# Starting credits for the counting semaphores of the dense-product pipeline (transpose, multiply, copy-out, store), with the first chunk of the first product pass peeled

A Trainium2 kernel in raw Bass, reviewed for correctness before it was run.

## The reference

~~~python
import numpy as np
import jax
import jax.numpy as jnp
def _softmax(x, axis=-1):
    return jax.nn.softmax(x, axis=axis)
def _gelu(x):
    return jax.nn.gelu(x, approximate=True)
def _silu(x):
    return jax.nn.silu(x)
def _sigmoid(x):
    return jax.nn.sigmoid(x)
def _layernorm(x, axis=-1, eps=1e-05):
    m = jnp.mean(x, axis=axis, keepdims=True)
    v = jnp.var(x, axis=axis, keepdims=True)
    return (x - m) / jnp.sqrt(v + eps)
def _scatter_add(tgt, idx, src, axis=0):
    return tgt.at[idx].add(src)
def _segment_sum(src, seg, n):
    return jax.ops.segment_sum(src, seg, n)
kernel_name = 'mk_gnn_resnorm_d2_gnn_r16_66db2a'
def setup_inputs(seed: int=0):
    np.random.seed(seed)
    _w = jnp.asarray
    def _rec_inputs():
        import jax
        import jax.numpy as jnp
        _gk = jax.random.key(seed)
        x = -0.0003713 + 1 * jax.random.normal(jax.random.fold_in(_gk, 1), (3125, 256), jnp.float32)
        src = jax.random.randint(jax.random.fold_in(_gk, 2), (100000,), 0, 3125, jnp.int32)
        dst = jnp.minimum((3125 * jax.random.uniform(jax.random.fold_in(_gk, 3), (100000,)) ** 2.0).astype(jnp.int32), 49999)
        _o = jnp.argsort(dst, stable=True)
        src = src[_o]
        dst = dst[_o]
        edge_type_4 = jax.random.randint(jax.random.fold_in(_gk, 12), (100000,), 0, 4, jnp.int32)
        return (x, src, dst, edge_type_4)
    x, src, dst, edge_type_4 = _rec_inputs()
    def _L0_gnn_setup():
        import jax, jax.numpy as jnp
        import numpy as np
        N_NODES = 3125
        key = jax.random.key(seed)
        k1, k2, k3 = jax.random.split(key, 3)
        x = jax.random.normal(k1, (N_NODES, 256), dtype=jnp.float32)
        W = jax.random.normal(k2, (256, 256), dtype=jnp.float32) * (1.0 / np.sqrt(256))
        edge_index = jax.random.randint(k3, (2, 100000), 0, N_NODES, dtype=jnp.int64)
        return {'x': x, 'W': W, 'edge_index': edge_index}
    _L0_gnn_all = _L0_gnn_setup()
    _L0_gnn_in = {k: v for k, v in _L0_gnn_all.items() if k in ('W',)}
    del _L0_gnn_all
    def _L1_gnn_setup():
        import jax, jax.numpy as jnp
        import numpy as np
        N_NODES = 3125
        N_EDGES = 50000
        DIM = 256
        DEPTH = 4
        N_REL = 4
        EPS = 1e-05
        def _rgcn_layer(X, W, root, bias, gamma, beta, src, dst, etype, inv_deg):
            h = jnp.einsum('ni,rio->rno', X, W)
            msg = h[etype, src] * inv_deg[:, None]
            agg = jax.ops.segment_sum(msg, dst, num_segments=X.shape[0])
            out = agg + X @ root + bias
            mu = jnp.mean(out, axis=-1, keepdims=True)
            var = jnp.mean(jnp.square(out - mu), axis=-1, keepdims=True)
            out = (out - mu) * jax.lax.rsqrt(var + EPS) * gamma + beta
            out = jax.nn.elu(out)
            return out + X
        key = jax.random.key(seed)
        ks = jax.random.split(key, 8)
        scale = 1.0 / np.sqrt(DIM)
        return {'node_embedding': jax.random.normal(ks[0], (N_NODES, DIM), jnp.float32), 'weights': jax.random.normal(ks[1], (DEPTH, N_REL, DIM, DIM), jnp.float32) * scale, 'roots': jax.random.normal(ks[2], (DEPTH, DIM, DIM), jnp.float32) * scale, 'biases': jax.random.normal(ks[3], (DEPTH, DIM), jnp.float32) * 0.01, 'ln_gamma': jnp.ones((DEPTH, DIM), jnp.float32), 'ln_beta': jnp.zeros((DEPTH, DIM), jnp.float32), 'edge_index': jax.random.randint(ks[4], (2, N_EDGES), 0, N_NODES, jnp.int32), 'edge_type': jax.random.randint(ks[5], (N_EDGES,), 0, N_REL, jnp.int32)}
    _L1_gnn_all = _L1_gnn_setup()
    _L1_gnn_in = {k: v for k, v in _L1_gnn_all.items() if k in ('weights', 'roots', 'biases', 'ln_gamma', 'ln_beta')}
    del _L1_gnn_all
    return {'x': x, 'src': src, 'dst': dst, 'edge_type_4': edge_type_4, 'L0_gnn_W': _L0_gnn_in['W'], 'L1_gnn_weights': _L1_gnn_in['weights'], 'L1_gnn_roots': _L1_gnn_in['roots'], 'L1_gnn_biases': _L1_gnn_in['biases'], 'L1_gnn_ln_gamma': _L1_gnn_in['ln_gamma'], 'L1_gnn_ln_beta': _L1_gnn_in['ln_beta']}
def reference(x, src, dst, edge_type_4, L0_gnn_W, L1_gnn_weights, L1_gnn_roots, L1_gnn_biases, L1_gnn_ln_gamma, L1_gnn_ln_beta):
    import jax
    import jax.numpy as jnp
    def _L0_gnn_ref(x, W, edge_index):
        import jax, jax.numpy as jnp
        import numpy as np
        N_NODES = 3125
        N = x.shape[0]
        src, dst = (edge_index[0], edge_index[1])
        h = x @ W
        deg = jax.ops.segment_sum(jnp.ones_like(dst, dtype=h.dtype), dst, num_segments=N)
        deg_inv_sqrt = jnp.where(deg > 0, jax.lax.rsqrt(jnp.maximum(deg, 1)), 0.0)
        norm = deg_inv_sqrt[src] * deg_inv_sqrt[dst]
        msgs = h[src] * norm[:, None]
        out = jax.ops.segment_sum(msgs, dst, num_segments=N)
        return out
    def _L1_gnn_ref(node_embedding, weights, roots, biases, ln_gamma, ln_beta, edge_index, edge_type):
        import jax, jax.numpy as jnp
        import numpy as np
        N_NODES = 3125
        N_EDGES = 50000
        DIM = 256
        DEPTH = 4
        N_REL = 4
        EPS = 1e-05
        def _rgcn_layer(X, W, root, bias, gamma, beta, src, dst, etype, inv_deg):
            h = jnp.einsum('ni,rio->rno', X, W)
            msg = h[etype, src] * inv_deg[:, None]
            agg = jax.ops.segment_sum(msg, dst, num_segments=X.shape[0])
            out = agg + X @ root + bias
            mu = jnp.mean(out, axis=-1, keepdims=True)
            var = jnp.mean(jnp.square(out - mu), axis=-1, keepdims=True)
            out = (out - mu) * jax.lax.rsqrt(var + EPS) * gamma + beta
            out = jax.nn.elu(out)
            return out + X
        src, dst = (edge_index[0], edge_index[1])
        cnt = jnp.zeros((node_embedding.shape[0], N_REL), node_embedding.dtype)
        cnt = cnt.at[dst, edge_type].add(1.0)
        inv_deg = 1.0 / jnp.maximum(cnt[dst, edge_type], 1.0)
        X = node_embedding
        for l in range(DEPTH):
            X = _rgcn_layer(X, weights[l], roots[l], biases[l], ln_gamma[l], ln_beta[l], src, dst, edge_type, inv_deg)
        return X
    edge_index = jnp.stack([src, dst])
    x = _layernorm(x + _L0_gnn_ref(x, L0_gnn_W, edge_index), axis=-1)
    x = _layernorm(x + _L1_gnn_ref(x, L1_gnn_weights, L1_gnn_roots, L1_gnn_biases, L1_gnn_ln_gamma, L1_gnn_ln_beta, edge_index, edge_type_4), axis=-1)
    return x
_drawn_inputs = setup_inputs
def setup_inputs(seed=0):
    import zlib
    import numpy as np
    out = dict(_drawn_inputs(seed))
    spreads = {'L1_gnn_ln_gamma': (1.0, 0.2), 'L1_gnn_ln_beta': (0.0, 0.1)}
    factors = {'L1_gnn_biases': 8.0}
    for name, (base, spread) in spreads.items():
        noise = np.random.default_rng([zlib.crc32(name.encode()), seed]).standard_normal(out[name].shape)
        drawn = base * np.exp(spread * noise) if base else spread * noise
        out[name] = jnp.asarray(drawn.astype(out[name].dtype))
    for name, factor in factors.items():
        out[name] = (out[name] * factor).astype(out[name].dtype)
    return out
~~~

## The kernel before

This version passed the check below.

~~~python
import concourse.bass as bass
from concourse import mybir
from contextlib import ExitStack
def build_program(nc, x, src, dst, etype, w0, weights, roots, biases, gammas, betas, out,
                  h0_table, h_table, inv_dram):
    f32, f16, i32 = mybir.dt.float32, mybir.dt.float16, mybir.dt.int32
    ALU = mybir.AluOpType
    ACT = mybir.ActivationFunctionType
    AXX = mybir.AxisListType.X
    N, D = x.shape
    E = src.shape[0]
    L, R = weights.shape[0], weights.shape[1]
    P = 128
    NW = -(-N // P)
    TAIL = N - (NW - 1) * P
    NPAD = NW * P
    KT = D // P
    EP = 125
    EC = E // EP
    assert EP * EC == E
    NT = (E + NW * (P - 1)) // P
    HALF = 13
    BODY = 2 * HALF
    NG = NT // BODY
    assert NG * BODY == NT
    MT = NT + HALF
    RING = HALF
    NPS = 4
    SR, SU = 4, 8
    HB = NT // 2
    assert HB * 2 == NT and HB <= 512 and EC % SU == 0
    CW = 5
    NC = NW // CW
    CD = CW * D
    EPS = 1e-5
    LOWBITS = 9
    LOW = 1 << LOWBITS
    ctx = ExitStack()
    with ctx:
        def sb(name, shape, dt=f32):
            return ctx.enter_context(nc.sbuf_tensor(name, shape, dt))
        def sem(name):
            return ctx.enter_context(nc.semaphore(name))
        ident = sb("ident", [P, P])
        ones = sb("ones", [P, P])
        before = sb("before", [EP, EP])
        iota = sb("iota", [P, R * P])
        iota16 = sb("iota16", [P, NT], f16)
        zeros16 = sb("zeros16", [P, 512], f16)
        g_src = sb("g_src", [P, NT], i32)
        g_rel = sb("g_rel", [P, NT], i32)
        node = sb("node", [P, MT])
        key = sb("key", [P, NT])
        weight = sb("weight", [P, MT])
        win_f = sb("win_f", [P, NT])
        win_i = sb("win_i", [1, NT], i32)
        dis = sb("dis", [P, NW])
        X = sb("X", [P, NW * D])
        arena = sb("arena", [P, 12800 + 6400])
        X1 = arena[:, 0:NW * D]
        expo = arena[:, 6400:6400 + CD]
        acc = arena[:, 12800:12800 + NW * D]
        inv_b = arena[:, 0:R * NPAD]
        msg = sb("msg", [P, RING, D])
        idx = sb("idx", [P, BODY], i32)
        emat = sb("emat", [P, BODY, P])
        found = sb("found", [P, 2, R, P], f16)
        w0_sb = sb("w0_sb", [P, KT, D])
        w_sb = sb("w_sb", [P, KT, R, D])
        root_sb = sb("root_sb", [P, KT, D])
        bias_sb = sb("bias_sb", [1, D])
        gamma_sb = sb("gamma_sb", [P, D])
        beta_sb = sb("beta_sb", [P, D])
        xt = sb("xt", [P, 2, D])
        hout = sb("hout", [P, CW, R * D])
        stats = sb("stats", [P, NW, 6])
        mean = sb("mean", [P, NW])
        gap = sb("gap", [P, NW])
        sd = sb("sd", [P, NW])
        rstd = sb("rstd", [P, NW])
        nmr = sb("nmr", [P, NW])
        at = [0]
        def tmp(cols, dt=f32):
            a = arena[0:EP, at[0]:at[0] + cols]
            at[0] += cols
            return a if dt is f32 else a.bitcast(dt)
        src_i, dst_i, typ_i = tmp(EC, i32), tmp(EC, i32), tmp(EC, i32)
        t1_i, t2_i = tmp(EC, i32), tmp(EC, i32)
        d_hi, d_lo, val_a, val_b, rel_win = tmp(EC), tmp(EC), tmp(EC), tmp(EC), tmp(EC)
        pos, pos_hi, pos_lo = tmp(EC), tmp(EC), tmp(EC)
        hit, run, one_row = tmp(EC), tmp(EC), tmp(EC)
        tile_hot = tmp(SR * NT // 2, f16).rearrange("p (s n) -> p s n", s=SR)
        slot_a = tmp(SR * P // 2, f16).rearrange("p (s n) -> p s n", s=SR)
        slot_b = tmp(SR * P // 2, f16).rearrange("p (s n) -> p s n", s=SR)
        slot_d = tmp(SR * P // 2, f16).rearrange("p (s n) -> p s n", s=SR)
        rw_hot = tmp(SR * R * NW // 2, f16).rearrange("p (s n) -> p s n", s=SR)
        assert at[0] <= 19200
        a_i = msg[:, 0:4, :].rearrange("p a b -> p (a b)")[:, 0:NT].bitcast(i32)
        b_i = msg[:, 4:8, :].rearrange("p a b -> p (a b)")[:, 0:NT].bitcast(i32)
        c_i = msg[:, 8:12, :].rearrange("p a b -> p (a b)")[:, 0:NT].bitcast(i32)
        tot = sb("tot", [P, NW])
        n_tiles_i = sb("n_tiles_i", [P, NW], i32)
        n_tiles = sb("n_tiles", [P, NW])
        t_end = sb("t_end", [P, NW])
        t_start = sb("t_start", [P, NW])
        run0 = sb("run0", [P, NW])
        cnt = sb("cnt", [P, R * NW])
        inv = sb("inv", [P, R * NW])
        inv_t = sb("inv_t", [R * NW, P])
        deg = sb("deg", [P, NW])
        deg1 = sb("deg1", [P, NW])
        deg_s = sb("deg_s", [P, NW])
        banks = [ctx.enter_context(nc.psum_tensor(f"bank{i}", [P, 512], f32)) for i in range(8)]
        agg_ps = banks[0:NPS]
        xt_ps = banks[0:2]
        root_ps = banks[2:4]
        rel_ps = [banks[4:6], banks[6:8]]
        sa_ps, sb_ps, cnt_ps, misc_ps, inv_ps = banks[0:2], banks[2:4], banks[4], banks[5], banks[6]
        s_edges = sem("s_edges")
        s_x = sem("s_x")
        s_w0 = sem("s_w0")
        s_w = sem("s_w")
        s_gb = sem("s_gb")
        s_const = sem("s_const")
        s_pool = sem("s_pool")
        s_dve = sem("s_dve")
        s_tot = sem("s_tot")
        s_base = sem("s_base")
        s_hot = sem("s_hot")
        s_sort_mm = sem("s_sort_mm")
        s_sorted = sem("s_sorted")
        s_inv = sem("s_inv")
        s_inv_t = sem("s_inv_t")
        s_inv_s = sem("s_inv_s")
        s_inv_w = sem("s_inv_w")
        s_inv_b = sem("s_inv_b")
        s_deg = sem("s_deg")
        s_degs = sem("s_degs")
        s_dis = sem("s_dis")
        s_xpad = sem("s_xpad")
        s_tp = sem("s_tp")
        s_xt = sem("s_xt")
        s_hmm = sem("s_hmm")
        s_hev = sem("s_hev")
        s_hw = [sem(f"s_hw{j}") for j in range(CW)]
        s_idx = sem("s_idx")
        s_msg = [sem(f"s_msg{k}") for k in range(RING)]
        s_em = sem("s_em")
        s_mm = sem("s_mm")
        s_acc = sem("s_acc")
        s_stat = sem("s_stat")
        s_sd = sem("s_sd")
        s_rstd = sem("s_rstd")
        s_norm = sem("s_norm")
        s_min = sem("s_min")
        s_exp = sem("s_exp")
        s_xr = sem("s_xr")
        s_apart = sem("s_apart")
        s_out = sem("s_out")
        MM0 = BODY
        ACC0 = NPS
        block = ctx.enter_context(nc.Block())
        def cols(tensor, start, n):
            return tensor[:, bass.ds(start, n)]
        def apart(eng):
            eng.sem_inc(s_apart, 1)
        @block.sync
        def _(sp):
            for lst, at_ in ((src, src_i), (dst, dst_i), (etype, typ_i)):
                sp.dma_start(at_, lst.rearrange("(p t) -> p t", p=EP)).then_inc(s_edges, 16)
            xv = X[:, :].rearrange("p (w d) -> p w d", w=NW)
            sp.dma_start(xv[:, 0:NW - 1, :],
                         x[0:(NW - 1) * P, :].rearrange("(w p) d -> p w d", p=P)).then_inc(s_x, 16)
            sp.wait_ge(s_xpad, 1)
            sp.dma_start(xv[0:TAIL, NW - 1, :], x[(NW - 1) * P:N, :]).then_inc(s_x, 16)
            sp.dma_start(w0_sb[:, :, :], w0.rearrange("(k p) o -> p k o", p=P)).then_inc(s_w0, 16)
            def load_weights(l):
                for k in range(KT):
                    sp.dma_start(w_sb[:, k, :, :],
                                 weights[bass.ds(l, 1), :, k * P:(k + 1) * P, :]
                                 .rearrange("l r p o -> p (l r) o")).then_inc(s_w, 16)
                sp.dma_start(root_sb[:, :, :],
                             roots[bass.ds(l, 1), :, :].rearrange("l (k p) o -> p (l k) o", p=P)
                             ).then_inc(s_w, 16)
                sp.dma_start(bias_sb[:, :], biases[bass.ds(l, 1), :]).then_inc(s_w, 16)
            def load_affine(l):
                for v, to in ((gammas, gamma_sb), (betas, beta_sb)):
                    sp.dma_start(to[:, :], v[bass.ds(l, 1), :].to_broadcast([P, D])
                                 ).then_inc(s_gb, 16)
            load_weights(0)
            load_affine(0)
            sp.wait_ge(s_inv_s, 1)
            sp.dma_start(inv_dram[:, :], inv_t[:, :]).then_inc(s_inv_w, 16)
            sp.wait_ge(s_inv_w, 16)
            sp.dma_start(inv_b, inv_dram.rearrange("(a r) d -> a (r d)", a=1)
                         .to_broadcast([P, R * NPAD])).then_inc(s_inv_b, 16)
            h0_view = h0_table.rearrange("(w p) o -> w p o", p=P)
            h_view = h_table.rearrange("(r w p) o -> w p r o", r=R, p=P)
            def store_products(hq, first):
                with sp.Fori(0, NC) as c:
                    for j in range(CW):
                        sp.wait_ge(s_hev, hq * NW + c * CW + (j + 1))
                        if first:
                            sp.dma_start(h0_view[bass.ds(c * CW + j, 1), :, :]
                                         .rearrange("w p o -> (w p) o"),
                                         hout[:, j, 0:D]).then_inc(s_hw[j], 16)
                        else:
                            sp.dma_start(h_view[bass.ds(c * CW + j, 1), :, :, :]
                                         .rearrange("w p r o -> (w p) r o"),
                                         hout[:, j, :].rearrange("p (r o) -> p r o", r=R)
                                         ).then_inc(s_hw[j], 16)
            store_products(0, True)
            store_products(1, False)
            with sp.Fori(1, L) as q:
                sp.wait_ge(s_hmm, (q + 1) * NW)
                load_weights(q)
                store_products(q + 1, False)
                sp.wait_ge(s_xr, (q + 1) * NC)
                load_affine(q)
            ov = acc.rearrange("p (w d) -> p w d", w=NW)
            sp.wait_ge(s_norm, (L + 2) * NC)
            sp.dma_start(out[0:(NW - 1) * P, :].rearrange("(w p) d -> p w d", p=P),
                         ov[:, 0:NW - 1, :]).then_inc(s_out, 16)
            sp.dma_start(out[(NW - 1) * P:N, :], ov[0:TAIL, NW - 1, :]).then_inc(s_out, 16)
            sp.wait_ge(s_out, 32)
        @block.gpsimd
        def _(pool):
            pool.memset(X[:, (NW - 1) * D:NW * D], 0.0).then_inc(s_xpad, 1)
            pool.iota(iota[:, :], [[1, R * P]], base=0, channel_multiplier=0,
                      allow_small_or_imprecise_dtypes=True)
            pool.iota(iota16[:, :], [[1, NT]], base=0, channel_multiplier=0,
                      allow_small_or_imprecise_dtypes=True)
            pool.memset(zeros16[:, :], 0.0)
            pool.memset(ones[:, :], 1.0)
            pool.memset(before[:, :], 1.0).then_inc(s_pool, 1)
            pool.memset(ident[:, :], 0.0).then_inc(s_pool, 1)
            pool.wait_ge(s_pool, 1)
            pool.affine_select(out=before[:, :], in_=before[:, :], compare_op=ALU.is_gt, fill=0.0,
                               base=0, pattern=[[1, EP]], channel_multiplier=-1)
            pool.wait_ge(s_pool, 2)
            pool.affine_select(out=ident[:, :], in_=ident[:, :], compare_op=ALU.not_equal,
                               fill=1.0, base=0, pattern=[[-1, P]], channel_multiplier=1
                               ).then_inc(s_const, 1)
            def gather(q, table):
                for j in range(CW):
                    pool.wait_ge(s_hw[j], (q + 1) * (16 * NC))
                apart(pool)
                with pool.Fori(0, NG) as g:
                    for k in range(BODY):
                        if k % HALF == 0:
                            pool.wait_ge(s_idx, q * (2 * NG) + g * 2 + (k // HALF + 1))
                        pool.wait_ge(s_mm, q * NT + g * BODY + (MM0 + k + 1 - RING))
                        apart(pool)
                        pool.indirect_dma_start(
                            out=msg[:, k % RING, :], out_offset=None, in_=table[:, :],
                            in_offset=bass.IndirectOffsetOnAxis(ap=idx[:, k:k + 1], axis=0)
                        ).then_inc(s_msg[k % RING], 16)
            gather(0, h0_table)
            with pool.Fori(1, L) as q:
                gather(q, h_table)
            gather(L, h_table)
        @block.tensor
        def _(pe):
            pe.wait_ge(s_const, 1)
            pe.wait_ge(s_tot, 1)
            pe.matmul(misc_ps[0:EP, 0:NW], before[:, :], tot[0:EP, :], start=True, stop=True
                      ).then_inc(s_mm, MM0)
            pe.matmul(misc_ps[:, 64:64 + NW], ones[0:EP, :], tot[0:EP, :],
                      start=True, stop=True).then_inc(s_base, 1)
            sums = [(sa_ps[0], HB), (sa_ps[1], HB), (sb_ps[0], HB), (sb_ps[1], HB),
                    (cnt_ps, R * NW)]
            for ps, n in sums:
                mm = pe.matmul(ps[:, 0:n], zeros16[0:EP, 0:P], zeros16[0:EP, 0:n],
                               start=True, stop=False)
            mm.then_inc(s_sort_mm, SR)
            with pe.Fori(0, EC // SU) as i:
                for k in range(SU):
                    s = k % SR
                    pe.wait_ge(s_hot, i * SU + (k + 1))
                    for b in range(2):
                        hot = tile_hot[:, s, b * HB:(b + 1) * HB]
                        pe.matmul(sa_ps[b][:, 0:HB], slot_a[:, s, :], hot, start=False, stop=False)
                    for b in range(2):
                        hot = tile_hot[:, s, b * HB:(b + 1) * HB]
                        pe.matmul(sb_ps[b][:, 0:HB], slot_b[:, s, :], hot, start=False, stop=False)
                    pe.matmul(cnt_ps[:, 0:R * NW], slot_d[:, s, :], rw_hot[:, s, :],
                              start=False, stop=False).then_inc(s_sort_mm, 1)
            for ps, n in sums:
                mm = pe.matmul(ps[:, 0:n], zeros16[0:EP, 0:P], zeros16[0:EP, 0:n],
                               start=False, stop=True)
            mm.then_inc(s_sorted, 1)
            pe.wait_ge(s_inv, 1)
            pe.transpose(inv_ps[0:R * NW, 0:P], inv[:, :], ident[:, :]).then_inc(s_inv_t, 1)
            def transpose_window(hq, c, j):
                n = hq * NW + c * CW + j
                pe.wait_ge(s_xt, n if j == 0 else n - 1)
                for k in range(KT):
                    tp = pe.transpose(xt_ps[j % 2][:, k * P:(k + 1) * P],
                                      X[:, c * CD + j * D + k * P:c * CD + j * D + (k + 1) * P],
                                      ident[:, :])
                tp.then_inc(s_tp, 1)
            def multiply_window(hq, c, j, first):
                n = hq * NW + c * CW + j
                pe.wait_ge(s_xt, n + 1)
                pe.wait_ge(s_hev, n if j == 0 else n - 1)
                xk = [xt[:, j % 2, k * P:(k + 1) * P] for k in range(KT)]
                if first:
                    for k in range(KT):
                        mm = pe.matmul(rel_ps[j % 2][0][:, 0:D], xk[k], w0_sb[:, k, :],
                                       start=(k == 0), stop=(k == KT - 1))
                else:
                    for h in range(2):
                        for k in range(KT):
                            pe.matmul(rel_ps[j % 2][h][:, :], xk[k],
                                      w_sb[:, k, 2 * h:2 * h + 2, :].rearrange("p r o -> p (r o)"),
                                      start=(k == 0), stop=(k == KT - 1))
                    for k in range(KT):
                        pe.matmul(root_ps[j % 2][:, 0:D], xk[k], root_sb[:, k, :],
                                  start=(k == 0), stop=False)
                    mm = pe.matmul(root_ps[j % 2][:, 0:D], ones[0:1, :], bias_sb[:, :],
                                   start=False, stop=True)
                mm.then_inc(s_hmm, 1)
            def products(hq, first):
                if first:
                    pe.wait_ge(s_x, 32)
                    pe.wait_ge(s_w0, 16)
                    pe.wait_ge(s_dis, 1)
                else:
                    pe.wait_ge(s_w, hq * (16 * (KT + 2)))
                for c in range(NC):
                    if not first:
                        pe.wait_ge(s_xr, (hq - 1) * NC + c + 1)
                    transpose_window(hq, c, 0)
                    for j in range(CW):
                        if j + 1 < CW:
                            transpose_window(hq, c, j + 1)
                        multiply_window(hq, c, j, first)
            def aggregate(q):
                pe.wait_ge(s_hev, (q + 1) * NW)
                apart(pe)
                with pe.Fori(0, NG) as g:
                    for k in range(BODY):
                        pe.wait_ge(s_em, q * MT + g * BODY + (k + 1))
                        pe.wait_ge(s_msg[k % RING],
                                   (q * (2 * NG) + g * 2 + (k // RING + 1)) * 16)
                        lag = 2 if k < 2 else NPS
                        pe.wait_ge(s_acc, q * NT + g * BODY + (ACC0 + k + 1 - lag))
                        pe.matmul(agg_ps[k % NPS][:, 0:D], emat[:, k, :], msg[:, k % RING, :],
                                  start=True, stop=True).then_inc(s_mm, 1)
            products(0, True)
            aggregate(0)
            products(1, False)
            with pe.Fori(1, L) as q:
                aggregate(q)
                products(q + 1, False)
            aggregate(L)
        @block.scalar
        def _(act):
            act.wait_ge(s_deg, 1)
            act.activation(deg_s[:, :], deg1[:, :], ACT.Sqrt).then_inc(s_degs, 1)
            def copy_transpose(hq, c, j):
                n = hq * NW + c * CW + j
                act.wait_ge(s_tp, n + 1)
                act.wait_ge(s_hmm, n if j == 0 else n - 1)
                act.copy(xt[:, j % 2, :], xt_ps[j % 2][:, 0:D]).then_inc(s_xt, 1)
            def copy_products(hq, c, j, first):
                n = hq * NW + c * CW + j
                act.wait_ge(s_hmm, n + 1)
                act.wait_ge(s_hw[j], (hq * NC + c) * 16)
                if first:
                    act.activation(hout[:, j, 0:D], rel_ps[j % 2][0][:, 0:D], ACT.Identity,
                                   scale=cols(dis, c * CW + j, 1)).then_inc(s_hev, 1)
                else:
                    for h in range(2):
                        act.copy(hout[:, j, h * 2 * D:(h + 1) * 2 * D], rel_ps[j % 2][h][:, :])
                    act.copy(cols(acc, c * CD + j * D, D), root_ps[j % 2][:, 0:D]
                             ).then_inc(s_hev, 1)
            def copy_chunk(hq, c, first=False):
                copy_transpose(hq, c, 0)
                for j in range(CW):
                    if j + 1 < CW:
                        copy_transpose(hq, c, j + 1)
                    copy_products(hq, c, j, first)
            def copy_rows(q, table):
                with act.Fori(0, NG) as g:
                    for h in range(2):
                        act.wait_ge(s_mm, q * NT + g * BODY + (MM0 - HALF + h * HALF))
                        act.copy(idx[:, h * HALF:(h + 1) * HALF],
                                 cols(table, g * BODY + h * HALF, HALF)).then_inc(s_idx, 1)
            def root_of_variance(q):
                act.wait_ge(s_stat, q + 1)
                act.activation(sd[:, :], sd[:, :], ACT.Sqrt).then_inc(s_sd, 1)
                act.wait_ge(s_rstd, q + 1)
            def normalise(c, to):
                for j in range(CW):
                    a = act.activation(cols(to, c * CD + j * D, D), cols(acc, c * CD + j * D, D),
                                       ACT.Identity, bias=cols(nmr, c * CW + j, 1),
                                       scale=cols(rstd, c * CW + j, 1))
                a.then_inc(s_norm, 1)
            def exponentials(q, c):
                act.wait_ge(s_min, (q - 1) * NC + c + 1)
                act.activation(expo, expo, ACT.Exp).then_inc(s_exp, 1)
            act.wait_ge(s_dis, 1)
            with act.Fori(0, NC) as c:
                copy_chunk(0, c, True)
            copy_rows(0, g_src)
            root_of_variance(0)
            normalise(0, X)
            with act.Fori(1, NC) as c:
                normalise(c, X)
                copy_chunk(1, c - 1)
            copy_chunk(1, NC - 1)
            with act.Fori(1, L) as q:
                copy_rows(q, g_rel)
                root_of_variance(q)
                normalise(0, acc)
                normalise(1, acc)
                exponentials(q, 0)
                with act.Fori(2, NC) as c:
                    normalise(c, acc)
                    exponentials(q, c - 1)
                    copy_chunk(q + 1, c - 2)
                exponentials(q, NC - 1)
                copy_chunk(q + 1, NC - 2)
                copy_chunk(q + 1, NC - 1)
            copy_rows(L, g_rel)
            root_of_variance(L)
            normalise(0, acc)
            with act.Fori(1, NC) as c:
                normalise(c, acc)
                exponentials(L, c - 1)
            exponentials(L, NC - 1)
            root_of_variance(L + 1)
            with act.Fori(0, NC) as c:
                normalise(c, acc)
        @block.vector
        def _(dve):
            steps = [0]
            def done(ins, more=0):
                steps[0] += 1
                ins.then_inc(s_dve, 1)
                dve.wait_ge(s_dve, more + steps[0])
            dve.memset(one_row, 1.0)
            dve.wait_ge(s_edges, 48)
            dve.wait_ge(s_const, 1)
            done(dve.tensor_scalar(t1_i, dst_i, 7, None, ALU.arith_shift_right))
            dve.tensor_copy(d_hi, t1_i)
            done(dve.scalar_tensor_tensor(rel_win, typ_i, float(NW), t1_i, ALU.mult, ALU.add))
            done(dve.tensor_scalar(t1_i, dst_i, P - 1, None, ALU.bitwise_and))
            dve.tensor_copy(d_lo, t1_i)
            done(dve.tensor_scalar(t1_i, t1_i, 3, None, ALU.logical_shift_left))
            done(dve.tensor_scalar(t2_i, src_i, LOWBITS, None, ALU.arith_shift_right))
            done(dve.tensor_tensor(t1_i, t1_i, t2_i, ALU.bitwise_or))
            done(dve.tensor_scalar(val_b, t1_i, 1.0, None, ALU.add))
            done(dve.tensor_scalar(t2_i, src_i, LOW - 1, 2, ALU.bitwise_and,
                                   ALU.logical_shift_left))
            done(dve.tensor_tensor(t2_i, t2_i, typ_i, ALU.bitwise_or))
            dve.tensor_copy(val_a, t2_i)
            with dve.Fori(0, NW) as w:
                c = dve.tensor_scalar(hit, d_hi, iota[0:EP, bass.ds(w, 1)], None,
                                      ALU.is_equal, ALU.add, accum_out=tot[0:EP, bass.ds(w, 1)])
                c.then_inc(s_dve, 1)
                dve.wait_ge(s_dve, w + (steps[0] + 1))
            steps[0] += NW
            done(dve.memset(pos, 0.0))
            dve.sem_inc(s_tot, 1)
            dve.wait_ge(s_base, 1)
            done(dve.tensor_scalar(n_tiles_i[:, :], misc_ps[:, 64:64 + NW], float(P - 1), None,
                                   ALU.add))
            done(dve.tensor_scalar(n_tiles_i[:, :], n_tiles_i[:, :], 7, None,
                                   ALU.arith_shift_right))
            done(dve.tensor_copy(n_tiles[:, :], n_tiles_i[:, :]))
            done(dve.tensor_tensor_scan(t_end[:, :], ones[:, 0:NW], n_tiles[:, :], 0.0,
                                        ALU.mult, ALU.add))
            done(dve.tensor_tensor(t_start[:, :], t_end[:, :], n_tiles[:, :], ALU.subtract))
            done(dve.scalar_tensor_tensor(run0[0:EP, :], t_start[0:EP, :], float(P),
                                          misc_ps[0:EP, 0:NW], ALU.mult, ALU.add))
            done(dve.tensor_scalar(run0[0:EP, :], run0[0:EP, :], -1.0, None, ALU.add))
            n0 = steps[0]
            with dve.Fori(0, NW) as w:
                steps[0] = n0
                m = w * 4
                done(dve.tensor_scalar(hit, d_hi, iota[0:EP, bass.ds(w, 1)], None,
                                       ALU.is_equal), m)
                done(dve.tensor_tensor_scan(run, one_row, hit, run0[0:EP, bass.ds(w, 1)],
                                            ALU.mult, ALU.add), m)
                done(dve.tensor_tensor(run, run, hit, ALU.mult), m)
                done(dve.tensor_tensor(pos, pos, run, ALU.add), m)
            steps[0] = n0 + 4 * NW
            done(dve.tensor_copy(t1_i, pos))
            done(dve.tensor_scalar(t2_i, t1_i, 7, None, ALU.arith_shift_right))
            done(dve.tensor_copy(pos_hi, t2_i))
            done(dve.tensor_scalar(t2_i, t1_i, P - 1, None, ALU.bitwise_and))
            done(dve.tensor_copy(pos_lo, t2_i))
            lane = iota[0:EP, 0:P]
            with dve.Fori(0, EC // SU) as i:
                for k in range(SU):
                    s = k % SR
                    t = i * SU + k
                    def at_t(v):
                        return v[:, bass.ds(t, 1)]
                    dve.wait_ge(s_sort_mm, i * SU + (k + 1))
                    dve.tensor_scalar(tile_hot[:, s, :], iota16[0:EP, :], at_t(pos_hi), None,
                                      ALU.is_equal)
                    dve.tensor_scalar(slot_a[:, s, :], lane, at_t(pos_lo), at_t(val_a),
                                      ALU.is_equal, ALU.mult)
                    dve.tensor_scalar(slot_b[:, s, :], lane, at_t(pos_lo), at_t(val_b),
                                      ALU.is_equal, ALU.mult)
                    dve.tensor_scalar(slot_d[:, s, :], lane, at_t(d_lo), None, ALU.is_equal)
                    dve.tensor_scalar(rw_hot[:, s, :], iota16[0:EP, 0:R * NW], at_t(rel_win),
                                      None, ALU.is_equal).then_inc(s_hot, 1)
            dve.wait_ge(s_sorted, 1)
            done(dve.tensor_copy(cnt[:, :], cnt_ps[:, 0:R * NW]))
            done(dve.tensor_scalar(inv[:, :], cnt[:, :], 1.0, None, ALU.max))
            dve.reciprocal(inv[:, :], inv[:, :]).then_inc(s_inv, 1)
            done(dve.tensor_reduce(deg[:, :], cnt[:, :].rearrange("p (r w) -> p w r", r=R),
                                   AXX, ALU.add))
            dve.tensor_scalar(deg1[:, :], deg[:, :], 1.0, None, ALU.max).then_inc(s_deg, 1)
            for b in range(2):
                half = slice(b * HB, (b + 1) * HB)
                dve.tensor_copy(a_i[:, half], sa_ps[b][:, 0:HB])
                dve.tensor_scalar(b_i[:, half], sb_ps[b][:, 0:HB], -1.0, None, ALU.add)
                done(dve.tensor_scalar(c_i[:, half], sb_ps[b][:, 0:HB], -1.0, 0.0, ALU.add,
                                       ALU.max))
            done(dve.tensor_scalar(b_i, b_i, 3, None, ALU.arith_shift_right))
            done(dve.memset(node[:, NT:MT], -1.0))
            done(dve.memset(weight[:, NT:MT], 0.0))
            done(dve.tensor_copy(node[:, 0:NT], b_i))
            done(dve.tensor_scalar(c_i, c_i, 7, LOWBITS, ALU.bitwise_and,
                                   ALU.logical_shift_left))
            done(dve.tensor_scalar(b_i, a_i, 2, None, ALU.arith_shift_right))
            done(dve.tensor_tensor(g_src[:, :], b_i, c_i, ALU.bitwise_or))
            done(dve.tensor_scalar(a_i, a_i, 3, None, ALU.bitwise_and))
            dve.scalar_tensor_tensor(g_rel[:, :], a_i, float(NPAD), g_src[:, :],
                                     ALU.mult, ALU.add)
            done(dve.scalar_tensor_tensor(key[:, :], a_i, float(P), node[:, 0:NT],
                                          ALU.mult, ALU.add))
            dve.wait_ge(s_inv_t, 1)
            dve.tensor_copy(inv_t[:, :], inv_ps[0:R * NW, 0:P]).then_inc(s_inv_s, 1)
            dve.wait_ge(s_degs, 1)
            done(dve.reciprocal(deg_s[:, :], deg_s[:, :]))
            dve.scalar_tensor_tensor(dis[:, :], deg[:, :], 0.0, deg_s[:, :],
                                     ALU.is_gt, ALU.mult).then_inc(s_dis, 1)
            done(dve.memset(win_f[:, :], -1.0))
            with dve.Fori(0, NW) as w:
                dve.scalar_tensor_tensor(win_f[:, :], iota16[:, :], t_start[:, bass.ds(w, 1)],
                                         win_f[:, :], ALU.is_ge, ALU.add).then_inc(s_dve, 1)
                dve.wait_ge(s_dve, w + (steps[0] + 1))
            steps[0] += NW
            done(dve.tensor_copy(win_i[:, :], win_f[0:1, :]))
            dve.memset(acc, 0.0).then_inc(s_acc, ACC0)
            def edge_matrix(q, t, k, first, free):
                if free is not None:
                    dve.wait_ge(s_mm, free)
                dve.tensor_scalar(emat[:, k % BODY, :], iota[:, 0:P],
                                  node[:, bass.ds(t, 1)],
                                  None if first else weight[:, bass.ds(t, 1)],
                                  ALU.is_equal, ALU.bypass if first else ALU.mult
                                  ).then_inc(s_em, 1)
            inv_v = inv_b.rearrange("p (r w d) -> p r w d", r=R, w=NW)
            key_v = iota[:, :].rearrange("p (r d) -> p r d", r=R)
            def messages(q, first):
                for k in range(HALF):
                    edge_matrix(q, k, k, first, None)
                if first:
                    dve.wait_ge(s_inv_b, 16)
                with dve.Fori(0, NG) as g:
                    for h in range(2):
                        _, wins = nc.values_load_multi_w_load_instructions(
                            win_i[0:1, bass.ds(g * BODY + h * HALF, HALF)],
                            engines=[mybir.EngineType.DVE],
                            min_val=0, max_val=NW - 1,
                            skip_runtime_bounds_check_because="a tile's window is counted over NW windows")
                        for i in range(HALF):
                            k = h * HALF + i
                            t = g * BODY + k
                            edge_matrix(q, t + HALF, k + HALF, first,
                                        q * NT + g * BODY + (MM0 + k + HALF + 1 - BODY))
                            if first:
                                dve.scalar_tensor_tensor(
                                    found[:, k % 2, :, :], key_v, key[:, bass.ds(t, 1)],
                                    inv_v[:, :, bass.ds(wins[i], 1), :]
                                    .rearrange("p r w d -> p r (w d)"),
                                    ALU.is_equal, ALU.mult, accum_out=weight[:, bass.ds(t, 1)])
                            dve.wait_ge(s_mm, q * NT + g * BODY + (MM0 + k + 1))
                            dve.wait_ge(s_acc, q * NT + g * BODY + (ACC0 + k))
                            a = cols(acc, wins[i] * D, D)
                            dve.tensor_tensor(a, a, agg_ps[k % NPS][:, 0:D], ALU.add
                                              ).then_inc(s_acc, 1)
            def statistics(w, more):
                done(dve.bn_stats(stats[:, bass.ds(w, 1), :].rearrange("p w s -> p (w s)"),
                                  cols(acc, w * D, D)), more)
            def scales(q, more):
                mean_e, dev_e, mean_o, dev_o = (stats[:, :, k] for k in (1, 2, 4, 5))
                done(dve.tensor_tensor(mean[:, :], mean_e, mean_o, ALU.add), more)
                done(dve.tensor_scalar(mean[:, :], mean[:, :], 0.5, None, ALU.mult), more)
                done(dve.tensor_tensor(gap[:, :], mean_e, mean_o, ALU.subtract), more)
                done(dve.scalar_tensor_tensor(gap[:, :], gap[:, :], 0.25, gap[:, :],
                                              ALU.mult, ALU.mult), more)
                done(dve.tensor_tensor(sd[:, :], dev_e, dev_o, ALU.add), more)
                done(dve.scalar_tensor_tensor(sd[:, :], sd[:, :], 1.0 / D, gap[:, :],
                                              ALU.mult, ALU.add), more)
                dve.tensor_scalar(sd[:, :], sd[:, :], EPS, None, ALU.add).then_inc(s_stat, 1)
                dve.wait_ge(s_sd, q + 1)
                done(dve.reciprocal(rstd[:, :], sd[:, :]), more)
                dve.scalar_tensor_tensor(nmr[:, :], mean[:, :], -1.0, rstd[:, :],
                                         ALU.mult, ALU.mult).then_inc(s_rstd, 1)
            messages(0, True)
            dve.wait_ge(s_acc, ACC0 + NT)
            n0 = steps[0]
            with dve.Fori(0, NW) as w:
                steps[0] = n0
                done(dve.scalar_tensor_tensor(cols(acc, w * D, D), cols(acc, w * D, D),
                                              cols(dis, w, 1), cols(X, w * D, D),
                                              ALU.mult, ALU.add), w * 2)
                statistics(w, w * 2)
            steps[0] = n0 + 2 * NW
            scales(0, 0)
            with dve.Fori(0, NC) as c:
                dve.wait_ge(s_norm, c + 1)
                dve.tensor_copy(cols(X1, c * CD, CD), cols(X, c * CD, CD)).then_inc(s_xr, 1)
            def relational(q, more):
                messages(q, False)
                dve.wait_ge(s_acc, q * NT + (ACC0 + NT))
                apart(dve)
                n = steps[0]
                with dve.Fori(0, NW) as w:
                    steps[0] = n
                    statistics(w, w + more)
                steps[0] = n + NW
                scales(q, more)
                dve.wait_ge(s_gb, q * 32)
                apart(dve)
                n = steps[0]
                with dve.Fori(0, NC) as c:
                    steps[0] = n
                    m = c * 3 + more
                    y = cols(acc, c * CD, CD)
                    y3 = y.rearrange("p (w d) -> p w d", w=CW)
                    xc = cols(X, c * CD, CD)
                    dve.wait_ge(s_norm, q * NC + c + 1)
                    for v, op in ((gamma_sb, ALU.mult), (beta_sb, ALU.add)):
                        done(dve.tensor_tensor(y3, y3, v[:, :].rearrange("p (w d) -> p w d", w=1)
                                               .to_broadcast([P, CW, D]), op), m)
                    dve.tensor_scalar(expo, y, 0.0, None, ALU.min).then_inc(s_min, 1)
                    dve.wait_ge(s_exp, (q - 1) * NC + c + 1)
                    done(dve.scalar_tensor_tensor(y, y, 0.0, expo, ALU.max, ALU.add), m)
                    dve.scalar_tensor_tensor(xc, y, -1.0, xc, ALU.add, ALU.add
                                             ).then_inc(s_xr, 1)
                steps[0] = n + 3 * NC
            n0 = steps[0]
            per_layer = NW + 7 + 3 * NC
            with dve.Fori(1, L) as q:
                steps[0] = n0
                relational(q, (q - 1) * per_layer)
                assert steps[0] == n0 + per_layer
            steps[0] = n0 + (L - 1) * per_layer
            relational(L, 0)
            dve.wait_ge(s_xr, (L + 1) * NC)
            n0 = steps[0]
            with dve.Fori(0, NW) as w:
                steps[0] = n0
                done(dve.tensor_tensor(cols(acc, w * D, D), cols(X, w * D, D), cols(X1, w * D, D),
                                       ALU.add), w * 2)
                statistics(w, w * 2)
            steps[0] = n0 + 2 * NW
            scales(L + 1, 0)
_INS = ['x', 'src', 'dst', 'edge_type_4', 'L0_gnn_W', 'L1_gnn_weights', 'L1_gnn_roots',
        'L1_gnn_biases', 'L1_gnn_ln_gamma', 'L1_gnn_ln_beta']
def kernel(**inputs):
    import numpy as _np
    import concourse.bacc as _bacc
    from concourse.bass_utils import run_bass_kernel_spmd as _run
    f32 = mybir.dt.float32
    nc = _bacc.Bacc("TRN2", target_bir_lowering=False, num_devices=1)
    arrays, args = {}, []
    for name in _INS:
        a = _np.ascontiguousarray(inputs[name])
        arrays[f"in_{name}_dram"] = a
        args.append(nc.dram_tensor(f"in_{name}_dram", a.shape, mybir.dt.from_np(a.dtype),
                                   kind="ExternalInput").ap())
    n, d = inputs['x'].shape
    r = inputs['L1_gnn_weights'].shape[1]
    rows = -(-n // 128) * 128
    out = nc.dram_tensor("out_0_dram", (n, d), f32, kind="ExternalOutput").ap()
    h0_table = nc.dram_tensor("h0_table", (rows, d), f32, kind="Internal").ap()
    h_table = nc.dram_tensor("h_table", (r * rows, d), f32, kind="Internal").ap()
    inv_dram = nc.dram_tensor("inv_dram", (r * rows // 128, 128), f32, kind="Internal").ap()
    build_program(nc, *args, out, h0_table, h_table, inv_dram)
    res = _run(nc, [arrays], core_ids=[0])
    return res.results[0]["out_0_dram"]
~~~

## The change

The three semaphores that pace the dense products (`s_xt`, `s_hmm`, `s_hev`) now start from a credit of `BUF = 2`, one for each of the two alternating buffers. Every wait is then written as the window number plus a positive constant, in the style already used for `s_mm` with `MM0` and `s_acc` with `ACC0`. The first chunk of the first pass is taken out of ScalarE's loop, because its `hout` slots have no earlier store to wait for. No threshold should come out as zero any more, and the pipeline should keep its depth.

~~~diff
--- before.py
+++ after.py
@@ -158,8 +158,9 @@
         s_apart = sem("s_apart")
         s_out = sem("s_out")
         MM0 = BODY
         ACC0 = NPS
+        BUF = 2
         block = ctx.enter_context(nc.Block())
         def cols(tensor, start, n):
             return tensor[:, bass.ds(start, n)]
         def apart(eng):
@@ -198,9 +199,9 @@
             h_view = h_table.rearrange("(r w p) o -> w p r o", r=R, p=P)
             def store_products(hq, first):
                 with sp.Fori(0, NC) as c:
                     for j in range(CW):
-                        sp.wait_ge(s_hev, hq * NW + c * CW + (j + 1))
+                        sp.wait_ge(s_hev, hq * NW + c * CW + (BUF + j + 1))
                         if first:
                             sp.dma_start(h0_view[bass.ds(c * CW + j, 1), :, :]
                                          .rearrange("w p o -> (w p) o"),
                                          hout[:, j, 0:D]).then_inc(s_hw[j], 16)
@@ -211,9 +212,9 @@
                                          ).then_inc(s_hw[j], 16)
             store_products(0, True)
             store_products(1, False)
             with sp.Fori(1, L) as q:
-                sp.wait_ge(s_hmm, (q + 1) * NW)
+                sp.wait_ge(s_hmm, q * NW + (BUF + NW))
                 load_weights(q)
                 store_products(q + 1, False)
                 sp.wait_ge(s_xr, (q + 1) * NC)
                 load_affine(q)
@@ -272,8 +273,9 @@
             for ps, n in sums:
                 mm = pe.matmul(ps[:, 0:n], zeros16[0:EP, 0:P], zeros16[0:EP, 0:n],
                                start=True, stop=False)
             mm.then_inc(s_sort_mm, SR)
+            pe.sem_inc(s_hmm, BUF)
             with pe.Fori(0, EC // SU) as i:
                 for k in range(SU):
                     s = k % SR
                     pe.wait_ge(s_hot, i * SU + (k + 1))
@@ -292,18 +294,18 @@
             pe.wait_ge(s_inv, 1)
             pe.transpose(inv_ps[0:R * NW, 0:P], inv[:, :], ident[:, :]).then_inc(s_inv_t, 1)
             def transpose_window(hq, c, j):
                 n = hq * NW + c * CW + j
-                pe.wait_ge(s_xt, n if j == 0 else n - 1)
+                pe.wait_ge(s_xt, n + (BUF if j == 0 else BUF - 1))
                 for k in range(KT):
                     tp = pe.transpose(xt_ps[j % 2][:, k * P:(k + 1) * P],
                                       X[:, c * CD + j * D + k * P:c * CD + j * D + (k + 1) * P],
                                       ident[:, :])
                 tp.then_inc(s_tp, 1)
             def multiply_window(hq, c, j, first):
                 n = hq * NW + c * CW + j
-                pe.wait_ge(s_xt, n + 1)
-                pe.wait_ge(s_hev, n if j == 0 else n - 1)
+                pe.wait_ge(s_xt, n + (BUF + 1))
+                pe.wait_ge(s_hev, n + (BUF if j == 0 else BUF - 1))
                 xk = [xt[:, j % 2, k * P:(k + 1) * P] for k in range(KT)]
                 if first:
                     for k in range(KT):
                         mm = pe.matmul(rel_ps[j % 2][0][:, 0:D], xk[k], w0_sb[:, k, :],
@@ -335,9 +337,9 @@
                         if j + 1 < CW:
                             transpose_window(hq, c, j + 1)
                         multiply_window(hq, c, j, first)
             def aggregate(q):
-                pe.wait_ge(s_hev, (q + 1) * NW)
+                pe.wait_ge(s_hev, q * NW + (BUF + NW))
                 apart(pe)
                 with pe.Fori(0, NG) as g:
                     for k in range(BODY):
                         pe.wait_ge(s_em, q * MT + g * BODY + (k + 1))
@@ -355,33 +357,36 @@
                 products(q + 1, False)
             aggregate(L)
         @block.scalar
         def _(act):
+            act.sem_inc(s_xt, BUF)
+            act.sem_inc(s_hev, BUF)
             act.wait_ge(s_deg, 1)
             act.activation(deg_s[:, :], deg1[:, :], ACT.Sqrt).then_inc(s_degs, 1)
             def copy_transpose(hq, c, j):
                 n = hq * NW + c * CW + j
                 act.wait_ge(s_tp, n + 1)
-                act.wait_ge(s_hmm, n if j == 0 else n - 1)
+                act.wait_ge(s_hmm, n + (BUF if j == 0 else BUF - 1))
                 act.copy(xt[:, j % 2, :], xt_ps[j % 2][:, 0:D]).then_inc(s_xt, 1)
-            def copy_products(hq, c, j, first):
+            def copy_products(hq, c, j, first, stored):
                 n = hq * NW + c * CW + j
-                act.wait_ge(s_hmm, n + 1)
-                act.wait_ge(s_hw[j], (hq * NC + c) * 16)
+                act.wait_ge(s_hmm, n + (BUF + 1))
+                if stored:
+                    act.wait_ge(s_hw[j], (hq * NC + c) * 16)
                 if first:
                     act.activation(hout[:, j, 0:D], rel_ps[j % 2][0][:, 0:D], ACT.Identity,
                                    scale=cols(dis, c * CW + j, 1)).then_inc(s_hev, 1)
                 else:
                     for h in range(2):
                         act.copy(hout[:, j, h * 2 * D:(h + 1) * 2 * D], rel_ps[j % 2][h][:, :])
                     act.copy(cols(acc, c * CD + j * D, D), root_ps[j % 2][:, 0:D]
                              ).then_inc(s_hev, 1)
-            def copy_chunk(hq, c, first=False):
+            def copy_chunk(hq, c, first=False, stored=True):
                 copy_transpose(hq, c, 0)
                 for j in range(CW):
                     if j + 1 < CW:
                         copy_transpose(hq, c, j + 1)
-                    copy_products(hq, c, j, first)
+                    copy_products(hq, c, j, first, stored)
             def copy_rows(q, table):
                 with act.Fori(0, NG) as g:
                     for h in range(2):
                         act.wait_ge(s_mm, q * NT + g * BODY + (MM0 - HALF + h * HALF))
@@ -400,9 +405,10 @@
             def exponentials(q, c):
                 act.wait_ge(s_min, (q - 1) * NC + c + 1)
                 act.activation(expo, expo, ACT.Exp).then_inc(s_exp, 1)
             act.wait_ge(s_dis, 1)
-            with act.Fori(0, NC) as c:
+            copy_chunk(0, 0, True, stored=False)
+            with act.Fori(1, NC) as c:
                 copy_chunk(0, c, True)
             copy_rows(0, g_src)
             root_of_variance(0)
             normalise(0, X)
~~~

## The check

The check is the build for the chip, then a run in the instruction-level simulator with its race detector on. The run must end, and the outputs must be finite and agree with the reference within bounds. The ways it can end:

A. it passes
B. a data race: two accesses to the same memory (SBUF, PSUM or DRAM) that nothing orders, a PSUM bank conflict among them
C. a semaphore race: a wait that different increments can meet, or an increment or clear that is not ordered with a wait and can change what the wait sees
D. deadlock or hang: instructions wait on each other for ever, whether the build finds the cycle, the simulator stops, or the run times out
E. NaN or inf turns up in an output or on the way
F. wrong values: finite, but they differ from the reference by more than the check allows
G. a read of memory that was never written or still holds another tile's data, or an access out of bounds
H. the build refuses the kernel: no space, an operand or instruction that the hardware rules do not allow, or a check of the builder such as low-precision accumulation
I. the chip stops the program with an error

## The review, before the run

**Coverage of the shift.** A wait left behind would release two windows early, and a wait shifted without its credit would hang, so each use was traced.
- `s_hev` is waited on in `store_products`, `multiply_window` and `aggregate`.
- `s_hmm` is waited on in SP's layer loop, `copy_transpose` and `copy_products`.
- `s_xt` is waited on in `transpose_window` and `multiply_window`.

All eight waits moved by exactly 2. VectorE and GpSimd wait on none of the three. GpSimd goes through `s_hw`, and VectorE goes through `s_mm` and `s_xr`.

**Values.** NW = 25, NC = 5, CW = 5.
- `j == 0`: the old threshold n becomes n+2.
- `j > 0`: the old n-1 becomes `n + (BUF - 1)`, which is n+1.
- `copy_products`: n+1 becomes n+3.
- `store_products`: j+1 becomes `BUF + j + 1`.
- `aggregate`: (q+1)·25 becomes `q * NW + (BUF + NW)`, so 27 for q = 0 and 127 for q = 4. Five passes of 25 plus 2 give 127, so the last wait is met exactly.
- SP before `load_weights(q)`: 25q+27, meaning all products through pass q are finished. This is the same condition as before.

**Start-up deadlock.** ScalarE issues `act.sem_inc(s_xt, BUF)` and `act.sem_inc(s_hev, BUF)` before its first wait, so PE's first wait `s_xt >= 2` does not depend on a PE result. `pe.sem_inc(s_hmm, BUF)` comes after PE's waits on `s_const` and `s_tot`, and neither needs ScalarE. ScalarE first waits on `s_hmm` after `s_dis`, well past the sort. The first five windows run as before: transposes 0 and 1 pass on the credit, and transpose 2 needs `s_xt >= 3`, which is the copy of window 0.

**Semaphore races.** Each of the three is still incremented by one engine only: ScalarE for `s_xt` and `s_hev`, PE for `s_hmm`. The new point is a standalone `sem_inc` on a semaphore that is otherwise raised by `then_inc`. The Trainium skill, on its page "PSUM — Partial Sum Buffer", warns that an increment on a sequencer-only instruction does not show that earlier engine work has completed. Here the credit publishes no data. It precedes, in program order, every engine increment of the same semaphore, so the first two counts can only be the credit. This mix deserves the least trust, since the older credits ride on `then_inc`.

**Buffers in flight.**
- `xt_ps[j % 2]` and `xt[:, j % 2]`: CW is odd, so j = 4 and the next j = 0 share a parity. The stricter `j == 0` case is kept in `transpose_window` and `copy_transpose`.
- `rel_ps` and `root_ps`: the `s_hev` threshold in `multiply_window` keeps the same distance as before, the stricter `j == 0` case included.
- `hout[:, j]`: in chunk 0 of pass 0 the dropped wait had threshold (0·5+0)·16 = 0, so it ordered nothing. The peeled chunk is the first use of `hout`. The loop `act.Fori(1, NC)` still waits for 16·c, the store of the preceding chunk. Later passes keep `stored=True`.
- The sort banks are reused by the products only after `s_dis`, as before.

**Peeled chunk.** c = 0 as a Python integer makes `cols(dis, c * CW + j, 1)` a static slice, as `normalise(0, X)` already does with `rstd`. Windows 0–4 are peeled and the loop covers 5–24, so there are 25 `s_hev` increments in all. `s_dis` is still waited on before any read of `dis`.

**Build.** No memory or semaphore is added. `sem_inc` is already used on several engines, and increments larger than one occur already. `BUF` is bound before the engine bodies. A `sem_inc` directly before a `Fori` also occurs through `apart(pe)`.

**Numerics and reads.** No arithmetic, operand, address or dtype changes, and no read is moved ahead of its write.

Chances: A 0.90, B 0.02, C 0.04, D 0.02, E 0.002, F 0.005, G 0.003, H 0.008, I 0.002.

Forecast: A

## The result

The version passed the check.

## Which parts matter

Each of these was run through the same check:

- the change without its part at lines 296 to 305 (from `pe.wait_ge(s_xt, n if j == 0 else n - 1)`) of the kernel before: failed with a data race ("PsumBankConflict: PSUM bank conflict (core 0): Activation READ(bank0) and the earlier PE WRITE(bank0) both use PSUM bank 0, partitions 0-31, and nothing orders them: the earlier instruction is PE instruction #4021 and engine Activation is only synchronized with PE instructions through #4015. Two engines may not access one 2048-byte PSUM bank within the same 32-partition quadrant at the same time, reads included and whether or not their bytes overlap (here partitions 0-127 on PE and 0-127 on Activation): the bank is one single-ported RAM per partition and")
- the change without its part at lines 339 to 359 (from `pe.wait_ge(s_hev, (q + 1) * NW)`) of the kernel before: deadlocked ("DeadlockException: Deadlock detected! / simulate(): machine quiescent with 13 timeline(s) still parked — deadlock: /   core 0 I-1030: parked on DeviceAcquire { device: Engine { engine: PE, component: WAIT_STAGE }, role: OTHER, parts: DeviceParts { mask: 65535, mode: 0 } }")

## Why

The change adds 2 to the starting value of three semaphores and 2 to every wait on them. The difference between any wait and the work it counts is therefore unchanged. It holds only because both halves are complete, and the two partial runs break one half each.

**Reuse of `xt_ps` and `xt`.** `xt_ps = banks[0:2]`, and window j uses `xt_ps[j % 2]`. In pass 0, chunk 0, window 2 has n = 2. PE waits `pe.wait_ge(s_xt, n + (BUF if j == 0 else BUF - 1))`, which is 3: the credit of 2 plus ScalarE's copy of window 0. Only then may PE overwrite bank 0.

The run without the PE part kept `n - 1`, which is 1, while the credit of 2 still came from `act.sem_inc(s_xt, BUF)`. The transpose of window 2 then waited for no copy at all. That run failed with "PsumBankConflict", an Activation read of bank 0 against an earlier PE write. The only ScalarE read of bank 0 in the code is the `act.copy` in `copy_transpose`, so the report fits. By the code, 4,013 PE matmuls and transposes precede the products (2 + 5 + 800·5 + 5 + 1), so, if the tool counts these instructions alone and from 1, #4015 is the last transpose of window 0 and #4021 the last of window 2.

In that run `multiply_window`'s `s_xt` wait for window 0 was also met by the credit (threshold 1), so PE no longer waited for `xt` to be filled. That multiply comes before the transpose of window 2 in PE's order, so with its wait shifted to 3 it would by the code have held that transpose back too: the conflict needed both `s_xt` waits unshifted. The tool stopped at the bank conflict, so this second fault has no report of its own.

**Start-up.** The run without lines 339 to 359 lost `act.sem_inc(s_xt, BUF)`, `act.sem_inc(s_hev, BUF)` and the shift in `aggregate`, while the other waits stayed shifted.
- In PE's code, the first `transpose_window` waits for `s_xt >= 2` before its transposes and before `tp.then_inc(s_tp, 1)`.
- In ScalarE's code, the first `copy_transpose` waits for `s_tp >= 1` before its `act.copy` and that copy's `.then_inc(s_xt, 1)`.

PE waits for ScalarE and ScalarE for PE, with `s_xt` at 0. The run deadlocked. In the full version both credits come before ScalarE's first wait, so this cycle does not form.

**The PE credit.** `pe.sem_inc(s_hmm, BUF)` follows only PE's waits on `s_const` and `s_tot`. Without it, ScalarE's first `copy_transpose` would wait for `s_hmm >= 2`, while PE's first multiply waits for `s_xt >= 3`, which needs that copy. This would hang by count; not run.

**ScalarE's waits.** If `copy_transpose` had kept `n - 1`, the credit would meet that wait for window 2, but the `s_tp` wait would still hold the copy back: PE issues the transpose of window 2 after the multiply of window 0, and matmuls complete in program order. If `copy_products` had kept `n + 1`, it could read `rel_ps` before the matmul. Neither was run.

**`aggregate`.** The final threshold is 4·25 + 27 = 127, and `s_hev` ends at 125 + 2, so it is met exactly. This wait has a second cover. The first aggregate matmul of a pass also waits on `s_msg`, the gather waits on all `s_hw[j]`, and those stores follow `s_hev`. Whether the old threshold here would have failed alone is not settled, because the partial run removed the credits with it.

**The peeled chunk.** With `stored=False`, the dropped `s_hw` wait had threshold (0·5 + 0)·16 = 0, so it ordered nothing. The chunk is the first use of `hout`. Windows 0–4 are peeled and windows 5–24 looped, 25 in all. A peel that was not matched by `act.Fori(1, NC)` would repeat chunk 0 and break the counts; not run.

The runs do not show that the peel or the shifts in SP's waits are each needed.

## On a chip

No run on a chip is shown. The credits are standalone `sem_inc` instructions, and the Trainium skill's "PSUM — Partial Sum Buffer" page says an increment on a sequencer-only instruction is no completion signal; by the code nothing depends on that here, since the credits publish no data and precede every engine increment of the same semaphore. The same page reports that a bank collision on trn2 raises an error and mostly returns wrong data, so the preserved bank ordering matters there too, but whether the chip run is clean is open.

## The review in hindsight

The forecast was right. The deciding step was the list of all eight waits on `s_hev`, `s_hmm` and `s_xt`, with the finding that "All eight waits moved by exactly 2". Its opening sentence also named both failure modes in advance: a wait left behind "would release two windows early, and a wait shifted without its credit would hang". The two partial runs showed these, one as a bank conflict and one as a deadlock.

The start-up paragraph closed the deadlock by placing the ScalarE credits before that engine's first wait and working out `s_xt >= 3` for transpose 2. With that wait and `multiply_window`'s `s_xt` wait both unshifted, PE reached bank 0 too early.

The review gave its least trust to the mix of `sem_inc` and `then_inc` on one semaphore. That proved harmless in the simulator, and the argument given, one incrementing engine with the credit first in program order, is sound. It did not note that `aggregate`'s wait is also covered through `s_hw` and `s_msg`, which is an omission and not an error.

## What to carry to other kernels

When a counting semaphore is given a starting credit, list every wait on it across all engines and check that each moved by the credit. Here, unshifted PE waits led to a PSUM bank conflict, and shifted waits without the ScalarE credits led to a deadlock. Place the credit before any wait that depends on the other engine, and work out the first few thresholds with numbers, including the first reuse of each alternating buffer.
